# A change to a kernel

A Trainium2 kernel in raw Bass. Each change is traced through the code before it is run; then its result is given, and at the end why.

## The inputs

From the reference program:

~~~python
kernel_name = 'mk_adj_preln_d2_adj_r2_3a23d5'
_drawn_inputs = setup_inputs
def setup_inputs(seed: int=0):
    np.random.seed(seed)
    _w = jnp.asarray
    def _rec_inputs():
        import jax
        import jax.numpy as jnp
        _gk = jax.random.key(seed)
        x = -0.000929 + 1 * jax.random.normal(jax.random.fold_in(_gk, 1), (4096, 128), jnp.float32)
        _a = jax.random.bernoulli(jax.random.fold_in(_gk, 2), 0.00390625, (4096, 4096))
        _a = jnp.logical_or(_a, jnp.eye(4096, dtype=bool))
        _af = _a.astype(jnp.float32)
        adj = _af
        return (x, adj)
    x, adj = _rec_inputs()
    def _L0_gnn_setup():
        import jax, jax.numpy as jnp
        import numpy as np
        N, DIN, DOUT = (4096, 128, 128)
        NEG = -9000000000000000.0
        ALPHA = 0.2
        key = jax.random.key(seed)
        kx, ka, kw, ks, kr = jax.random.split(key, 5)
        X = jax.random.normal(kx, (N, DIN), dtype=jnp.float32)
        A = (jax.random.uniform(ka, (N, N)) < 0.01).astype(jnp.float32)
        A = A.at[jnp.arange(N), jnp.arange(N)].set(1.0)
        lim_w = float(np.sqrt(6.0 / (DIN + DOUT)))
        W = jax.random.uniform(kw, (DOUT, DIN), jnp.float32, -lim_w, lim_w)
        b = jnp.zeros((DOUT,), jnp.float32)
        lim_a = float(np.sqrt(6.0 / (DOUT + 1)))
        a_s = jax.random.uniform(ks, (DOUT, 1), jnp.float32, -lim_a, lim_a)
        a_r = jax.random.uniform(kr, (DOUT, 1), jnp.float32, -lim_a, lim_a)
        return {'X': X, 'A': A, 'W': W, 'b': b, 'a_s': a_s, 'a_r': a_r}
    _L0_gnn_all = _L0_gnn_setup()
    _L0_gnn_in = {k: v for k, v in _L0_gnn_all.items() if k in ('W', 'b', 'a_s', 'a_r')}
    del _L0_gnn_all
    def _L1_gnn_setup():
        import jax, jax.numpy as jnp
        import numpy as np
        N, D = (4096, 128)
        EDGE_PROB = 0.005
        COS_EPS = 1e-08
        key = jax.random.key(seed)
        kx, ka = jax.random.split(key)
        x = jax.random.normal(kx, (N, D), dtype=jnp.float32)
        adj = (jax.random.uniform(ka, (N, N)) < EDGE_PROB).astype(jnp.float32)
        return {'t': jnp.float32(0.0), 'x': x, 'adj': adj, 'alpha': jnp.float32(0.5), 'beta': jnp.float32(1.0)}
    _L1_gnn_all = _L1_gnn_setup()
    _L1_gnn_in = {k: v for k, v in _L1_gnn_all.items() if k in ('t', 'alpha', 'beta')}
    del _L1_gnn_all
    return {'x': x, 'adj': adj, 'L0_gnn_W': _L0_gnn_in['W'], 'L0_gnn_b': _L0_gnn_in['b'], 'L0_gnn_a_s': _L0_gnn_in['a_s'], 'L0_gnn_a_r': _L0_gnn_in['a_r'], 'L1_gnn_t': _L1_gnn_in['t'], 'L1_gnn_alpha': _L1_gnn_in['alpha'], 'L1_gnn_beta': _L1_gnn_in['beta']}
def setup_inputs(seed=0):
    import zlib
    import numpy as np
    out = dict(_drawn_inputs(seed))
    spreads = {'L0_gnn_b': (0.0, 0.1)}
    factors = {}
    for name, (base, spread) in spreads.items():
        noise = np.random.default_rng([zlib.crc32(name.encode()), seed]).standard_normal(out[name].shape)
        drawn = base * np.exp(spread * noise) if base else spread * noise
        out[name] = jnp.asarray(drawn.astype(out[name].dtype))
    for name, factor in factors.items():
        out[name] = (out[name] * factor).astype(out[name].dtype)
    return out
~~~

## The kernel

This version passes the check below. Parts that the changes do not touch are left out, as marked.

~~~python
import math
from collections import namedtuple
from contextlib import ExitStack
from itertools import takewhile
import concourse.bass as bass
from concourse import mybir
ALU = mybir.AluOpType
ACT = mybir.ActivationFunctionType
F32 = mybir.dt.float32
F16 = mybir.dt.float16
BF16 = mybir.dt.bfloat16
U8 = mybir.dt.uint8
U16 = mybir.dt.uint16
F8 = mybir.dt.float8e5
AX = mybir.AxisListType
P = 128
SLOPE = 0.2
LN_EPS = 1e-5
COS_EPS = 1e-8
HN_SCALE = 256.0
DH_SCALE = 1024.0
H_SCALE = 64.0
EDGE = 1.0
EDGE_F8 = 2.0 ** -16
Y_SCALE = 8.0
U32 = mybir.dt.uint32
I32 = mybir.dt.int32
HALVES = 2
P_SCALE = 32768.0
G_SCALE = 16384.0
BELOW = 1.0 - 2.0 ** -11
H_MAX = 11.4
TINY = 1e-30
def gat_then_cosine_diffusion(nc, x, adjT, WT, params, out):
    N, D = x.shape
    T = N // P
    CW = 1024
    C = N // CW
    R = CW // P
    HW = CW // 2
    RH = R // 2
    A = D + 1
    BK = 3
    NT = C * T
    LOADS = 6
    GROUP = 4
    TP = T // 2
    assert D == P and N == C * CW
    assert T * EDGE < 256
    def bank(r):
        return r // BK, (r % BK) * A
    BANKS = [(k, min(BK, R - BK * k)) for k in range((R + BK - 1) // BK)]
    def wait(engine, semaphore, value):
        if not (isinstance(value, int) and value <= 0):
            engine.wait_ge(semaphore, value)
    with ExitStack() as ctx:
        def sb(name, shape, dt=F32):
            return ctx.enter_context(nc.sbuf_tensor(name, shape, dt))
        def sem(name):
            return ctx.enter_context(nc.semaphore(name))
        adj8 = sb("adj8", [P, NT, CW], U8)
        stage = sb("stage", [P, 4, CW])
        cbuf = sb("cbuf", [P, T * A])
        gbuf = sb("gbuf", [P, T, 2 * A], F16)
        res = sb("res", [P, T, D])
        wt = sb("wt", [P, 2, CW])
        degs = sb("degs", [P, 2, HW], U16)
        degb = sb("degb", [P, CW], BF16)
        ident = sb("ident", [P, P])
        ones = sb("ones", [P, P])
        ones16 = sb("ones16", [P, P], F16)
        onesb = sb("onesb", [P, 2], BF16)
        hcol = sb("hcol", [P, R], F16)
        bst = sb("bst", [P, R, 6])
        mv = sb("mv", [P, 2, R, 2])
        pow_in = sb("pow_in", [P, 3, T])
        rstd = sb("rstd", [P, T])
        dis = sb("dis", [P, T])
        invn = sb("invn", [P, T])
        half = sb("half", [P, T])
        nmr = sb("nmr", [P, T])
        ssq = sb("ssq", [P, T])
        disd = sb("disd", [P, T])
        vj = sb("vj", [P, T])
        gj = sb("gj", [P, T])
        rden = sb("rden", [P, R])
        sc = sb("sc", [P, 16])
        (C_RMAX, C_RTOP, C_M8R, C_M2R, C_PBS, C_BAS, C_EMA, C_SIG, C_MSIG,
         C_BSC, C_NB, C_E0, C_AS, C_T, C_BND, C_TAU) = range(16)
        def col(k):
            return sc[:, k:k + 1]
        def halves(words):
            return words.bitcast(F16).rearrange("p (i k) -> p k i", k=HALVES)
        def row(ap, t):
            return ap[:, bass.ds(t, 1), :].squeeze(1)
        def flat(ap):
            return ap.rearrange("p a b -> p (a b)")
        SHIFT = 16
        cb = cbuf[:, SHIFT:SHIFT + N]
        h1 = cbuf[:, SHIFT:SHIFT + N].rearrange("p (t d) -> p t d", d=D)
        hp = cbuf[:, :].bitcast(F16)[:, 0:T * (2 * D + 1)].rearrange("p (t a) -> p t a", a=2 * D + 1)
        late = flat(adj8[:, NT - T:NT, :]).bitcast(F32)
        h0T = late[:, 0:T * D]
        h0 = late[:, T * D:2 * T * D].rearrange("p (t d) -> p t d", d=D)
        wt3 = stage[:, 3, :]
        wk = flat(adj8[:, NT - T - 4:NT - T, :]).bitcast(F32)
        wk2 = flat(adj8[:, NT - T - 8:NT - T - 4, :]).bitcast(F32)
        abs_w, bound, abs_b = (wk2[:, k * P:(k + 1) * P] for k in range(3))
        H32 = flat(adj8[:, NT - T - 25:NT - T - 8, :]).bitcast(F32)[:, 0:T * A].rearrange("p (t a) -> p t a", a=A)
        def c_full(q):
            return stage[:, q % (C - 1), :]
        par_sb = wk[:, 0:4 * P + 4]
        w_sb, as_sb, bc_sb = wk[:, 0:P], wk[:, P:2 * P], wk[:, 2 * P:3 * P]
        ar_as = wk[:, 3 * P:3 * P + 2]
        alpha, beta = wk[:, 3 * P + 2:3 * P + 3], wk[:, 3 * P + 3:3 * P + 4]
        brow = wk[:, 3 * P + 4:4 * P + 5]
        wtr = wk[:, 4 * P + 8:4 * P + 8 + A]
        ws_sb = wk[:, 6 * P:7 * P]
        adj_words = flat(adj8[:, :, :]).bitcast(I32).rearrange("p (n i) -> p n i", i=CW // 4)
        degw = flat(degs[:, :, :]).bitcast(I32).rearrange("p (k i) -> p k i", k=2)
        dh = flat(stage[:, :, :]).bitcast(F16).rearrange("p (t k d) -> p t k d", k=2, d=D)
        yp = flat(stage[:, 0:2, :]).bitcast(F16).rearrange("p (b k i) -> p b k i", b=2, k=2)
        fin = flat(stage[:, 2:4, :])[:, 0:R * A].rearrange("p (r a) -> p r a", a=A)
        hnT = flat(gbuf[:, :, :])[:, 0:2 * N].rearrange("p (k i) -> p k i", k=2)
        hn = flat(degs[:, :, :]).bitcast(F16).rearrange("p (k t d) -> p k t d", k=2, d=D)
        hsum = ident[:, :]
        tot = degb[:, :].bitcast(F32)[:, 0:A]
        hparts = wt[:, 1, :].bitcast(F16).rearrange("p (k t d) -> p k t d", k=2, d=D)
        ps = ctx.enter_context(nc.psum_tensor("ps", [P, 8, 512], F32))
        def area(k):
            return flat(ps[:, 2 * k:2 * k + 2, :])
        def first_bank(c):
            return BK * (c % 2)
        def acc(fb, r, width):
            b, o = bank(r)
            return ps[:, fb + b, o:o + width]
        cbp = area(3)
        D_BANKS = ((0, 1), (2, 6))
        def deg_cols(fb):
            return ps[:, fb + 2, 260:260 + R]
        def accs(fb, k, n):
            return ps[:, fb + k, 0:n * A].rearrange("p (r a) -> p r a", a=A)
        PAIRS = ((1, 0), (2, 0), (2, 1), (3, 0), (3, 1))
        Step = namedtuple("Step", "s c t n kind z o")
        def kind(c, t):
            if (c, t // R) in PAIRS:
                return "X"
            return "S" if (t // R, c) in PAIRS else "P"
        def tiles_of(c):
            turned = [t for t in range(T) if kind(c, t) == "X"]
            made = [t for t in range(T) if kind(c, t) == "S"]
            plain = [t for t in range(T) if kind(c, t) == "P"]
            made = made[:R] + plain + made[R:] if c == 0 else made + plain
            if c == C - 1:
                for k, t in enumerate(made):
                    yield t
                    yield from turned[max(k - LEAD, 0):max(k - LEAD + 1, 0)]
                yield from turned[len(made) - LEAD:]
                return
            for k, t in enumerate(made):
                yield t
                yield from turned[k * len(turned) // len(made):(k + 1) * len(turned) // len(made)]
        LEAD = 3
        STEPS, Z_STEPS, S_STEPS, X_STEPS, P_STEPS = [], [], [], [], []
        for c in range(C):
            for t in tiles_of(c):
                same = {"X": X_STEPS, "S": S_STEPS, "P": P_STEPS}[kind(c, t)]
                st = Step(len(STEPS), c, t, c * T + t, kind(c, t), len(Z_STEPS), len(same))
                STEPS.append(st)
                same.append(st)
                if st.kind != "X":
                    Z_STEPS.append(st)
        assert len(STEPS) == NT
        Q_BUFFERS, U_BUFFERS, MASKS = 3, 5, 3
        U_BUFFER = [o % 3 if o < R else (o - R) % U_BUFFERS for o in range(len(S_STEPS))]
        U_USE = [U_BUFFER[:o + 1].count(b) for o, b in enumerate(U_BUFFER)]
        FEW, X_BUFFERS, MANY = 4, 8, 12
        X_BUFFER = [o % FEW if o < MANY else o % X_BUFFERS for o in range(len(X_STEPS))]
        XM_BUFFER = [st.o % (2 if st.c < C - 1 else 5) for st in X_STEPS]
        X_USE = [X_BUFFER[:o + 1].count(b) for o, b in enumerate(X_BUFFER)]
        def as_half(n, width):
            return flat(adj8[:, n:n + width, :]).bitcast(F16)
        def qbuf(z):
            k = z % Q_BUFFERS
            return wt[:, k, :] if k < 2 else flat(adj8[:, R:R + 4, :]).bitcast(F32)
        def ubuf(o):
            k = (R + 4, R + 8, R + 12, 0, 4)[U_BUFFER[o]]
            return as_half(k, 4).rearrange("p (r k i) -> p r k i", k=2, i=P)
        def blocks(ap):
            return ap.rearrange("p (r i) -> p r i", i=P)
        def before(uses, o):
            return max((a for a in range(o) if uses[a] == uses[o]), default=None)
        first_masks = as_half(T + 2 * R, 2 * R).rearrange("p (o i) -> p o i", o=R)
        def umask(o):
            if o < R:
                return first_masks[:, o, :]
            return as_half(R + 16 + 2 * (o % MASKS), 2)
        def xmask(o):
            k = XM_BUFFER[o]
            return flat(degs[:, :, :]).bitcast(F16) if k == 0 else as_half((T - 2, R + 16, R + 18, R + 20)[k - 1], 2)
        X_PLACES = [T + 2 * R + 4 * k for k in range(4)] + [T + 4 * k for k in range(4)]
        def xbuf(o):
            return as_half(X_PLACES[X_BUFFER[o]], 4).rearrange("p (k i) -> p k i", k=2)
        masks16 = nc.dram_tensor("masks16", [len(S_STEPS) - R, P, CW], F16, kind="Internal").ap()
        scratch = nc.dram_tensor("scratch", [C - 1, R, N, 2 * P], F16, kind="Internal").ap()
        BUFFERS = 3
        EARLY = 4
        def weights(n):
            b = n % BUFFERS
            return wt3 if b == 2 else wt[:, b, :]
        x_loaded = [sem(f"x_loaded{q}") for q in range(C)]
        w_loaded = sem("w_loaded")
        adj_loaded = [sem(f"adj_loaded{s}") for s in range(LOADS)]
        c_placed = sem("c_placed")
        consts_ready = sem("consts_ready")
        pow_asked = sem("pow_asked")
        pow_done = sem("pow_done")
        dve_step = sem("dve_step")
        wprod_ready = sem("wprod_ready")
        wprod_kept = sem("wprod_kept")
        abs_ready = sem("abs_ready")
        l1_psum = sem("l1_psum")
        g_scaled = sem("g_scaled")
        g_step = sem("g_step")
        nmr_ready = sem("nmr_ready")
        h0_ready = [sem(f"h0_ready{q}") for q in range(C)]
        h0T_psum = sem("h0T_psum")
        h0T_ready = sem("h0T_ready")
        H_psum = sem("H_psum")
        H_kept = sem("H_kept")
        s_psum = sem("s_psum")
        rmax_part = sem("rmax_part")
        rmax_row = sem("rmax_row")
        rmax_one = sem("rmax_one")
        rmax_all = sem("rmax_all")
        shift_ready = sem("shift_ready")
        vg_ready = sem("vg_ready")
        first_c = sem("first_c")
        c_step = sem("c_step")
        scal_ready = sem("scal_ready")
        g_ready = sem("g_ready")
        c_ready = sem("c_ready")
        p_ready = sem("p_ready")
        p_used = sem("p_used")
        count_step = sem("count_step")
        degb_ready = sem("degb_ready")
        deg_psum = sem("deg_psum")
        acc_free = sem("acc_free")
        den_ready = sem("den_ready")
        att_scaled = sem("att_scaled")
        att_added = sem("att_added")
        mean_summed = sem("mean_summed")
        var_summed = sem("var_summed")
        h1_ready = sem("h1_ready")
        ssq_ready = sem("ssq_ready")
        dh_hi = sem("dh_hi")
        dh_lo = sem("dh_lo")
        d_psum = [sem(f"d_psum{k}") for k in range(2)]
        d_free = [sem(f"d_free{k}") for k in range(2)]
        d_step = sem("d_step")
        hn_ready = sem("hn_ready")
        hn_split = sem("hn_split")
        hnT_turned = sem("hnT_turned")
        hp_hi = sem("hp_hi")
        hp_ready = sem("hp_ready")
        hsum_ready = sem("hsum_ready")
        tot_psum = sem("tot_psum")
        ne_ready = sem("ne_ready")
        y_whole = sem("y_whole")
        uhi_ready = sem("uhi_ready")
        ulo_ready = sem("ulo_ready")
        u_stored = [sem(f"u_stored{k}") for k in range(U_BUFFERS)]
        masks_loaded = sem("masks_loaded")
        masks_widened = sem("masks_widened")
        umask_loaded = [sem(f"umask_loaded{k}") for k in range(MASKS)]
        xmask_ready = sem("xmask_ready")
        x_turned = [sem(f"x_turned{k}") for k in range(X_BUFFERS)]
        z_ready = sem("z_ready")
        q_ready = sem("q_ready")
        y_ready = sem("y_ready")
        yhi_ready = sem("yhi_ready")
        y_used = sem("y_used")
        sums_ready = sem("sums_ready")
        sums_kept = sem("sums_kept")
        out_ready = sem("out_ready")
        stored = sem("stored")
        xt = x.rearrange("(t p) d -> p t d", p=P)
        ot = out.rearrange("(t p) d -> p t d", p=P)
        at = adjT.rearrange("(t p) (c i) -> c t p i", p=P, i=CW)
        POW_LN0 = [q + 1 for q in range(C)]
        def POW_DIS(c):
            return C + 2 * c + 1
        def POW_LN1(c):
            return C + 2 * c + 2
        POW_NORM = (3 * C + 1, 3 * C + 2)
        FIRST_GROUPS = [(hf, 2 * q + g) for q in range(T // (2 * GROUP)) for hf in range(2) for g in range(2)]
        def last(c):
            return isinstance(c, int) and c == C - 1
        H_BANK = (4, 0, 4, 4)
        TURNS = (0, 2, 1, 3)
        S_AREA = (0, 2, 1, 2)
        LOW_C = (0, 4, 6, 9)
        G_PARTS = [(0, 2), (2, R)] + [(q * R, (q + 1) * R) for q in range(1, C)]
        def wait_loaded(engine, m):
            engine.wait_ge(adj_loaded[m % LOADS], 16 * (m // LOADS + 1))
        block = ctx.enter_context(nc.Block())
        @block.sync
        def _(sp):
            sp.dma_start(par_sb, params).then_inc(w_loaded, 16)
            sp.dma_start(wtr[:, 0:D], WT).then_inc(w_loaded, 16)
            for q in range(C):
                sp.dma_start(res[:, q * R:(q + 1) * R, :], xt[:, q * R:(q + 1) * R, :]).then_inc(x_loaded[q], 16)
            for sub in range(2 * C):
                sp.wait_ge(hn_split, sub + 1)
                for k in range(2):
                    sp.dma_start_transpose(
                        hnT[:, k, sub * HW:(sub + 1) * HW].rearrange("p (t i) -> p t i", i=P),
                        hn[:, k, :, :].rearrange("p t d -> p (t d)")).then_inc(hnT_turned, 16)
            for o, st in enumerate(X_STEPS):
                ct, rows = st.t // R, slice(st.c * CW, (st.c + 1) * CW)
                sources = [a.o for a in S_STEPS if (a.c, a.t // R) == (ct, st.c)]
                if st.t % R == 0:
                    for a in sources:
                        sp.wait_ge(u_stored[U_BUFFER[a]], 16 * U_USE[a])
                if before(X_BUFFER, o) is not None:
                    sp.wait_ge(y_whole, X_STEPS[before(X_BUFFER, o)].s + 1)
                elif X_BUFFER[o] >= FEW:
                    sp.wait_ge(y_used, 2 * T)
                else:
                    sp.wait_ge(y_whole, S_STEPS[2 * o + 1].s + 1)
                sp.dma_start_transpose(xbuf(o), scratch[ct, st.t % R, rows, :]).then_inc(x_turned[X_BUFFER[o]], 16)
            pieces = [(c * R, (c + 1) * R) for c in range(C - 1)] + [(T - R + k * BK, T - R + k * BK + n) for k, n in BANKS]
            for k, (t0, t1) in enumerate(pieces):
                sp.wait_ge(out_ready, k + 1)
                sp.dma_start(ot[:, t0:t1, :], res[:, t0:t1, :]).then_inc(stored, 16)
            sp.wait_ge(stored, 16 * len(pieces))
        @block.gpsimd
        def _(pool):
            pool.memset(ident[:, :], 0.0).then_inc(consts_ready, 1)
            pool.memset(half[:, :], -0.5).then_inc(consts_ready, 1)
            pool.memset(ones[:, :], 1.0).then_inc(consts_ready, 1)
            pool.memset(ones16[:, :], 1.0).then_inc(consts_ready, 1)
            pool.memset(onesb[:, :], 1.0).then_inc(consts_ready, 1)
            pool.memset(hcol[:, :], H_SCALE).then_inc(consts_ready, 1)
            pool.wait_ge(consts_ready, 6)
            pool.affine_select(out=ident[:, :], in_=ident[:, :], compare_op=ALU.not_equal, fill=1.0, base=0,
                               pattern=[[-1, P]], channel_multiplier=1).then_inc(consts_ready, 1)
            def power(answer, dst, src, w):
                pool.wait_ge(pow_asked, answer)
                nc.gpsimd.tensor_tensor(dst[:, w], pow_in[:, src, w], half[:, w], ALU.pow).then_inc(pow_done, 1)
            def load(m):
                if m >= LOADS:
                    pool.wait_ge(adj_loaded[m % LOADS], 16 * (m // LOADS))
                c, t = m // TP, 2 * (m % TP)
                pool.dma_start(adj8[:, 2 * m:2 * m + 2, :],
                               at[c, t:t + 2].rearrange("t p i -> p t i")).then_inc(adj_loaded[m % LOADS], 16)
# ... lines 357 to 366 left out
            def make_G(part, t0, t1):
                product, high = H32[:, t0:t1, 0:D], gbuf[:, t0:t1, 0:D]
                nc.gpsimd.tensor_tensor(product, product, gj[:, t0:t1].unsqueeze(2).broadcast_to([P, t1 - t0, D]),
                                        ALU.mult).then_inc(g_step, 1)
                pool.wait_ge(g_step, 2 * part + 1)
                nc.gpsimd.tensor_copy(high, product).then_inc(g_step, 1)
                pool.wait_ge(g_step, 2 * part + 2)
                nc.gpsimd.tensor_tensor(gbuf[:, t0:t1, A:A + D], product, high, ALU.subtract).then_inc(g_ready, 1)
            def count_edges(c, k):
                m = c * TP + k
                wait_loaded(pool, m)
                if k == 1:
                    wait(pool, degb_ready, c)
                    before = adj_words[:, 2 * m - 2:2 * m, :]
                else:
                    pool.wait_ge(count_step, c * (TP - 1) + k - 1)
                    before = degw
                nc.gpsimd.tensor_tensor(degw, before, adj_words[:, 2 * m:2 * m + 2, :], ALU.add).then_inc(count_step, 1)
            def add_attention(c):
                pool.wait_ge(att_scaled, c + 1)
                w = slice(c * R, (c + 1) * R)
                nc.gpsimd.tensor_tensor(res[:, w, :], res[:, w, :], h1[:, w, :], ALU.add).then_inc(att_added, 1)
            for c in range(C):
                for k in range(TP):
# ... lines 391 to 400 left out
                    if k >= 1:
                        count_edges(c, k)
                    if c >= 1 and k == 4:
                        power(POW_DIS(c - 1), dis, 1, chunk_cols[c - 1])
                    if c >= 1 and k == 6:
                        add_attention(c - 1)
                    if c >= 1 and k == 12:
                        power(POW_LN1(c - 1), rstd, 0, chunk_cols[c - 1])
            power(POW_DIS(C - 1), dis, 1, chunk_cols[C - 1])
# ... lines 410 to 412 left out
            def load_mask(st):
                if st.o >= R + MASKS:
                    pool.wait_ge(y_whole, S_STEPS[st.o - MASKS].s + 1)
                pool.dma_start(umask(st.o), masks16[st.o - R]).then_inc(umask_loaded[st.o % MASKS], 16)
            def store_u(st):
                pool.wait_ge(ulo_ready, st.o + 1)
                pool.dma_start(scratch[st.c, :, st.t * P:(st.t + 1) * P, :].rearrange("r p i -> p r i"),
                               ubuf(st.o).rearrange("p r k i -> p r (k i)")).then_inc(u_stored[U_BUFFER[st.o]], 16)
# ... lines 421 to 431 left out
            for st in S_STEPS:
                store_u(st)
                if st.o == R - 2:
                    pool.wait_ge(masks_widened, 16 * (len(S_STEPS) - R) // 4)
                if R <= st.o + 2 < len(S_STEPS):
                    load_mask(S_STEPS[st.o + 2])
        @block.scalar
        def _(act):
            def normalize(dst, t):
                return nc.scalar.activation(dst, res[:, t, :], ACT.Relu, bias=nmr[:, t:t + 1], scale=rstd[:, t:t + 1])
# ... lines 442 to 449 left out
            def norm0(q):
                act.wait_ge(nmr_ready, q + 1)
                for t in range(q * R, (q + 1) * R):
                    ins = normalize(h0[:, t, :], t)
                ins.then_inc(h0_ready[q], 1)
            def keep_h0T(q):
                k = TURNS.index(q)
                act.wait_ge(h0T_psum, k + 1)
                nc.scalar.activation(h0T[:, q * CW:(q + 1) * CW], area(k % 2), ACT.Copy).then_inc(h0T_ready, 1)
# ... lines 459 to 463 left out
            def c_rectify(q, landed):
                act.wait_ge(s_psum, landed)
                if q == C - 1:
                    act.wait_ge(c_ready, 2)
                nc.scalar.activation(c_full(q), area(S_AREA[q]), ACT.Relu, bias=col(C_PBS),
                                     scale=1 - SLOPE).then_inc(c_step, 1)
            def c_exp(q):
                act.wait_ge(c_step, LOW_C[q] - 2)
                nc.scalar.activation(c_full(q), c_full(q), ACT.Exp, scale=-1.0).then_inc(c_step, 1)
                act.wait_ge(c_step, LOW_C[q] - 1)
                nc.scalar.activation(halves(cb[:, q * CW:(q + 1) * CW])[:, 1, :], c_full(q), ACT.Copy,
                                     scale=P_SCALE * BELOW).then_inc(c_step, 1)
            def place_c(q):
                act.wait_ge(c_ready, q + 2)
                wait(act, p_ready, q * T)
                nc.scalar.activation(cbp, cb[:, q * CW:(q + 1) * CW], ACT.Copy).then_inc(c_placed, 1)
# ... lines 480 to 505 left out
            def norm1(c, rows=range(R)):
                act.wait_ge(nmr_ready, 3 + c)
                for r in rows:
                    ins = normalize(h1[:, c * R + r, :], c * R + r)
                if R - 1 in rows:
                    ins.then_inc(h1_ready, 1)
            def dis_h(q, rows=range(R)):
                act.wait_ge(pow_done, POW_DIS(q))
                for r in rows:
                    t = q * R + r
                    ins = nc.scalar.activation(dh[:, t, 0, :], h1[:, t, :], ACT.Copy, scale=dis[:, t:t + 1])
                if R - 1 in rows:
                    ins.then_inc(dh_hi, 1)
            def squares(q):
                act.wait_ge(h1_ready, q + 1)
                if q == C - 1:
                    act.wait_ge(ssq_ready, q)
                for t in range(R):
                    squared = dh[:, q * R + t, 1, :] if q < C - 1 else area(2)[:, t * D:(t + 1) * D]
                    ins = nc.scalar.activation(squared, h1[:, q * R + t, :], ACT.Square,
                                               accum_out=ssq[:, q * R + t:q * R + t + 1])
                ins.then_inc(ssq_ready, 1)
            def scale_attention(c):
                act.wait_ge(den_ready, c + 1)
                for r in range(R):
                    ins = nc.scalar.activation(h1[:, c * R + r, :], acc(first_bank(c), r, D), ACT.Copy,
                                               scale=rden[:, r:r + 1])
                ins.then_inc(att_scaled, 1)
            def row_sums(c):
                act.wait_ge(att_added, c + 1)
                for r in range(R):
                    ins = nc.scalar.activation(h1[:, c * R + r, :], res[:, c * R + r, :], ACT.Copy, scale=-1.0 / D,
                                               accum_out=mv[:, 0, r, 0:1])
                ins.then_inc(mean_summed, 1)
                act.wait_ge(mean_summed, c + 1)
                for r in range(R):
                    ins = nc.scalar.activation(h1[:, c * R + r, :], res[:, c * R + r, :], ACT.Square,
                                               bias=mv[:, 0, r, 0:1], accum_out=mv[:, 0, r, 1:2])
                ins.then_inc(var_summed, 1)
# ... lines 545 to 556 left out
            def make_hn(c, hf):
                wait(act, hnT_turned, 32 * (2 * c + hf))
                for t in range(RH):
                    tile = c * R + hf * RH + t
                    ins = nc.scalar.activation(hn[:, 0, t, :], row(h1, tile), ACT.Copy, scale=invn[:, tile:tile + 1])
                ins.then_inc(hn_ready, 1)
            def high_hp(c):
                wait(act, hp_ready, c)
                nc.scalar.activation(hparts[:, 0, :, :], h1[:, bass.ds(c * R, R), :], ACT.Copy,
                                     scale=H_SCALE).then_inc(hp_hi, 1)
            def beside_diffusion(c, hf):
                make_hn(c, hf)
                if hf == 0:
                    high_hp(c - 1)
                if hf == 1 and last(c):
                    high_hp(c)
            norm1(C - 1)
# ... lines 574 to 584 left out
            def expo(z):
                act.wait_ge(z_ready, z + 1)
                if z == 1:
                    act.wait_ge(hp_ready, C)
                if z >= Q_BUFFERS:
                    prior = Z_STEPS[z - Q_BUFFERS]
                    if prior.kind == "S":
                        act.wait_ge(ulo_ready, prior.o + 1)
                    else:
                        act.wait_ge(y_whole, prior.s + 1)
                nc.scalar.activation(qbuf(z), area(z % 2), ACT.Exp, bias=col(C_NB), scale=col(C_BSC)).then_inc(q_ready, 1)
            def y_high(st):
                act.wait_ge(y_ready, st.o + 1)
                wait(act, y_used, st.s - 1)
                nc.scalar.activation(yp[:, st.s % 2, 0, :], qbuf(st.z), ACT.Copy).then_inc(yhi_ready, 1)
            def u_high(st):
                act.wait_ge(q_ready, st.z + 1)
                if before(U_BUFFER, st.o) is not None:
                    act.wait_ge(u_stored[U_BUFFER[st.o]], 16 * (U_USE[st.o] - 1))
                    act.wait_ge(y_whole, S_STEPS[before(U_BUFFER, st.o)].s + 1)
                elif st.o >= R:
                    act.wait_ge(y_ready, R)
                nc.scalar.activation(ubuf(st.o)[:, :, 0, :], blocks(qbuf(st.z)), ACT.Identity,
                                     bias=col(C_T)).then_inc(uhi_ready, 1)
            def widen_edges(st):
                if before(XM_BUFFER, st.o) is not None:
                    act.wait_ge(y_whole, X_STEPS[before(XM_BUFFER, st.o)].s + 1)
                elif XM_BUFFER[st.o] >= 2:
                    act.wait_ge(y_whole, S_STEPS[-1].s + 1)
                nc.scalar.activation(xmask(st.o), adj8[:, st.n, :], ACT.Copy).then_inc(xmask_ready, 1)
            def keep_sums(c):
                wait(act, out_ready, c)
                for k, n in BANKS:
                    if k < len(BANKS) - 1:
                        act.wait_ge(sums_ready, c * (len(BANKS) - 1) + k + 1)
                    else:
                        act.wait_ge(y_used, (c + 1) * T)
                    nc.scalar.activation(fin[:, k * BK:k * BK + n, :], accs(4, k, n), ACT.Copy).then_inc(sums_kept, 1)
            act.wait_ge(ne_ready, 1)
            for st in STEPS:
                if st.kind == "X":
                    continue
                expo(st.z)
                if st.z >= 1 and Z_STEPS[st.z - 1].kind == "P":
                    y_high(Z_STEPS[st.z - 1])
                if st.kind == "S":
                    u_high(st)
                for follower in takewhile(lambda a: a.kind == "X", STEPS[st.s + 1:]):
                    widen_edges(follower)
                if st.z >= 1 and st.c >= 1 and Z_STEPS[st.z - 1].s == st.c * T:
                    keep_sums(st.c - 1)
            if Z_STEPS[-1].kind == "P":
                y_high(Z_STEPS[-1])
        @block.tensor
        def _(pe):
# ... lines 640 to 646 left out
            def keep_clock(n, b):
                for _ in range(n):
                    pe.matmul(ps[:, b, 0:P], ones16[:, :], ones16[:, :], start=True, stop=True)
            def turn_h0(q):
                pe.wait_ge(h0_ready[q], 1)
                k = TURNS.index(q)
                wait(pe, h0T_ready, k - 1)
                for t in range(R):
                    mm = pe.transpose(area(k % 2)[:, t * P:(t + 1) * P], h0[:, q * R + t, :], ident[:, :])
                mm.then_inc(h0T_psum, 1)
# ... lines 657 to 670 left out
            def scores(q, parts=range(CW // 512)):
                for f in parts:
                    mm = pe.matmul(ps[:, 2 * S_AREA[q] + f, :], ws_sb,
                                   h0T[:, q * CW + f * 512:q * CW + (f + 1) * 512], start=True, stop=True)
                if CW // 512 - 1 in parts:
                    mm.then_inc(s_psum, 1)
# ... lines 677 to 699 left out
            def attend(c, k, k0=0):
                fb = first_bank(c)
                for t in (2 * k, 2 * k + 1):
# ... lines 703 to 705 left out
                    G = row(gbuf, 2 * k0 + t)
                    for r in range(R):
                        w = slice(r * P, (r + 1) * P)
                        pe.matmul(acc(fb, r, A), high[:, w], G[:, 0:A],
                                  start=t == 0 and isinstance(k0, int) and r % BK == 0, stop=False,
                                  skip_group_check=True)
                        pe.matmul(acc(fb, r, A), high[:, w], G[:, A:2 * A], start=False, stop=False,
# ... lines 713 to 716 left out
            def attend_three(c, k, k0=0):
                for m in range(k, k + 3):
                    attend(c, m, k0)
            def degrees(c):
                pe.wait_ge(degb_ready, c + 1)
                for r in range(R):
                    mm = pe.matmul(deg_cols(first_bank(c))[:, r:r + 1], degb[:, r * P:(r + 1) * P], onesb[:, 0:1],
                                   start=r == 0, stop=r == R - 1, skip_group_check=True)
                mm.then_inc(deg_psum, 1)
            for c in range(C):
                if c == 0:
# ... lines 728 to 733 left out
                    for q in range(2, C):
                        pe.wait_ge(g_ready, q + 1)
                        attend_three(0, 4 + 3 * (q - 2))
                        if q == C - 1:
                            pe.wait_ge(c_step, 2)
                            scores(q)
                    pe.wait_ge(g_ready, len(G_PARTS))
                    done = 4 + 3 * (C - 2)
                else:
# ... lines 743 to 757 left out
            def diffuse(c, hf, t):
                if t % R == 0:
                    pe.wait_ge(dh_lo, t // R + 1)
                edges = adj8[:, c * T + t, hf * HW:(hf + 1) * HW].bitcast(F8)
                for r in range(RH):
                    mm = pe.matmul(ps[:, D_BANKS[hf][r // 2], (r % 2) * 2 * D:(r % 2 + 1) * 2 * D],
                                   edges[:, r * P:(r + 1) * P], dh[:, t, :, :].rearrange("p k d -> p (k d)"),
                                   start=t == 0 and r % 2 == 0, stop=t == T - 1, skip_group_check=True)
                if t == T - 1:
                    mm.then_inc(d_psum[hf], 1)
            def diffuse_half(c, hf):
                pe.wait_ge(d_free[hf], c)
                for t in range(T):
                    diffuse(c, hf, t)
# ... lines 772 to 778 left out
            def cosine(st):
                z = st.z
                wait(pe, q_ready, z - 1)
                if z < 2:
                    pe.wait_ge(d_free[z], C)
                for a, b in ((0, 0), (0, 1), (1, 0)):
                    for f in range(CW // 512):
                        mm = pe.matmul(ps[:, 2 * (z % 2) + f, :], hnT[:, a, st.t * P:(st.t + 1) * P],
                                       hnT[:, b, st.c * CW + f * 512:st.c * CW + (f + 1) * 512],
                                       start=(a, b) == (0, 0), stop=a == 1, skip_group_check=True)
                mm.then_inc(z_ready, 1)
            def weigh(st):
                first, last = st.s % T == 0, st.s % T == T - 1
                pe.wait_ge(y_whole, st.s + 1)
                for r in range(R):
                    if first and r % BK == 0:
                        wait(pe, sums_kept, ((st.c - 1) * len(BANKS) + r // BK + 1) if st.c >= 1 else 0)
                    hi, lo = (yp[:, st.s % 2, k, r * P:(r + 1) * P] for k in range(2))
                    pe.matmul(acc(4, r, A), hi, hp[:, st.t, 0:A], start=first and r % BK == 0, stop=False,
                              skip_group_check=True)
                    pe.matmul(acc(4, r, D), hi, hp[:, st.t, A:A + D], start=False, stop=False, skip_group_check=True)
                    mm = pe.matmul(acc(4, r, A), lo, hp[:, st.t, 0:A], start=False, stop=False, skip_group_check=True)
                    if last and r % BK == BK - 1:
                        mm.then_inc(sums_ready, 1)
                mm.then_inc(y_used, 1)
            def weigh_two(one, two):
                pe.wait_ge(y_whole, two.s + 1)
                for k, n in BANKS:
                    for st in (one, two):
                        for r in range(k * BK, k * BK + n):
# ... lines 809 to 813 left out
                            mm = pe.matmul(acc(4, r, A), lo, hp[:, st.t, 0:A], start=False, stop=False,
                                           skip_group_check=True)
                    if k < len(BANKS) - 1:
                        mm.then_inc(sums_ready, 1)
                mm.then_inc(y_used, 2)
            AHEAD = 3
# ... lines 820 to 826 left out
            for st in STEPS:
                if st.kind != "X" and st.z + AHEAD < len(Z_STEPS):
                    cosine(Z_STEPS[st.z + AHEAD])
                if st.s < NT - 2:
# ... lines 831 to 833 left out
        def _(dve):
            class Chain:
                def __init__(self, semaphore, base=0):
                    self.semaphore, self.base, self.k = semaphore, base, 0
                def link(self, ins):
                    self.k += 1
                    ins.then_inc(self.semaphore, 1)
                    dve.wait_ge(self.semaphore, self.base + self.k)
            pro = Chain(dve_step)
            def row_stats(c, rows):
                for t in rows:
                    ins = nc.vector.bn_stats(bst[:, t, :], res[:, c * R + t, :])
                pro.link(ins)
            def ask_rstd(c, m=0):
                for t in range(R):
                    ins = nc.vector.bn_aggr(mv[:, m, t, :], bst[:, t, :])
                pro.link(ins)
                nc.vector.tensor_scalar(pow_in[:, 0, c * R:(c + 1) * R], mv[:, m, :, 1], LN_EPS, None,
                                        ALU.add).then_inc(pow_asked, 1)
            def statistics(c, m=0):
                row_stats(c, range(R))
                ask_rstd(c, m)
            def ask_rstd_sums(c):
                dve.wait_ge(var_summed, c + 1)
                nc.vector.tensor_scalar(pow_in[:, 0, c * R:(c + 1) * R], mv[:, 0, :, 1], 1.0 / D, LN_EPS,
                                        ALU.mult, ALU.add).then_inc(pow_asked, 1)
            def mean_shift(c, answer, m=0, sign=-1.0):
                dve.wait_ge(pow_done, answer)
                w = slice(c * R, (c + 1) * R)
                nc.vector.scalar_tensor_tensor(out=nmr[:, w], in0=mv[:, m, :, 0], scalar=sign, in1=rstd[:, w],
                                               op0=ALU.mult, op1=ALU.mult).then_inc(nmr_ready, 1)
            def center(q, m):
                w = slice(q * R, (q + 1) * R)
                pro.link(nc.vector.tensor_tensor(h0[:, w, :], res[:, w, :],
                                                 mv[:, m, :, 0:1].broadcast_to([P, R, D]), ALU.subtract))
            def norm0(q):
                dve.wait_ge(pow_done, POW_LN0[q])
                w = slice(q * R, (q + 1) * R)
                nc.vector.scalar_tensor_tensor(
                    out=h0[:, w, :], in0=h0[:, w, :], scalar=0.0, in1=rstd[:, w].unsqueeze(2).broadcast_to([P, R, D]),
                    op0=ALU.max, op1=ALU.mult).then_inc(h0_ready[q], 1)
            def keep_H(q):
                dve.wait_ge(H_psum, TURNS.index(q) + 1)
                for k, n in BANKS:
                    t0 = q * R + k * BK
                    ins = nc.vector.tensor_tensor(H32[:, t0:t0 + n, :], accs(H_BANK[q], k, n),
                                                  brow.unsqueeze(1).broadcast_to([P, n, A]), ALU.add)
                ins.then_inc(H_kept, 1)
# ... lines 882 to 924 left out
            def keep_last(k, n):
                t0 = (C - 1) * R + k * BK
                return nc.vector.tensor_tensor(H32[:, t0:t0 + n, 0:D], accs(H_BANK[-1], k, n)[:, :, 0:D],
                                               brow[:, 0:D].unsqueeze(1).broadcast_to([P, n, D]), ALU.add)
# ... lines 929 to 939 left out
            def weigh_ones():
                dve.wait_ge(vg_ready, 2)
                pro.link(nc.vector.tensor_scalar(gbuf[:, :, D], gj[:, :], G_SCALE, None, ALU.mult))
                pro.link(nc.vector.scalar_tensor_tensor(out=gbuf[:, :, A + D], in0=gj[:, :], scalar=G_SCALE,
                                                        in1=gbuf[:, :, D], op0=ALU.mult, op1=ALU.subtract))
                nc.vector.tensor_scalar(gj[:, :], gj[:, :], col(C_TAU), G_SCALE, ALU.mult,
                                        ALU.mult).then_inc(g_scaled, 1)
            def pack_v():
                dve.wait_ge(vg_ready, 1)
                pro.link(nc.vector.tensor_scalar(halves(disd[:, :])[:, 1, :], vj[:, :], P_SCALE * BELOW, None, ALU.mult))
                pro.link(nc.vector.scalar_tensor_tensor(out=halves(disd[:, :])[:, 0, :], in0=vj[:, :], scalar=P_SCALE,
                                                        in1=halves(disd[:, :])[:, 1, :], op0=ALU.mult,
                                                        op1=ALU.subtract))
# ... lines 953 to 965 left out
            def low_c(q):
                dve.wait_ge(c_step, LOW_C[q])
                words = halves(cb[:, q * CW:(q + 1) * CW])
                nc.vector.scalar_tensor_tensor(out=words[:, 0, :], in0=c_full(q), scalar=P_SCALE, in1=words[:, 1, :],
                                               op0=ALU.mult, op1=ALU.subtract).then_inc(c_ready, 1)
            def edge_weights(c, t):
                n = c * T + t
                wait_loaded(dve, n // 2)
                wait(dve, p_used, n + 1 - BUFFERS)
                nc.vector.scalar_tensor_tensor(out=weights(n), in0=cbp,
                                               scalar=disd[:, t:t + 1], in1=adj8[:, n, :],
                                               op0=ALU.max, op1=ALU.mult).then_inc(p_ready, 1)
            def sum_counts(c):
                dve.wait_ge(count_step, (c + 1) * (TP - 1))
                wait(dve, deg_psum, c)
                even, odd = (degs[:, k, :].bitcast(U8) for k in range(2))
                nc.vector.tensor_tensor(degb[:, :], even, odd, ALU.add).then_inc(degb_ready, 1)
            def edge_pair(c, k):
                edge_weights(c, 2 * k)
                edge_weights(c, 2 * k + 1)
            def edge_pairs(c, done, until=TP):
                for k in range(done, until):
                    edge_pair(c, k)
            def ask_dis(c):
                dve.wait_ge(deg_psum, c + 1)
                nc.vector.tensor_scalar(pow_in[:, 1, c * R:(c + 1) * R], deg_cols(first_bank(c)), EDGE,
                                        1.0 / (EDGE * DH_SCALE ** 2), ALU.max, ALU.mult).then_inc(pow_asked, 1)
            def invert_den(c):
                dve.wait_ge(p_used, (c + 1) * T)
                dve.wait_ge(deg_psum, c + 1)
                for k, n in BANKS:
                    ins = nc.vector.reciprocal(rden[:, k * BK:k * BK + n], accs(first_bank(c), k, n)[:, :, D])
                pro.link(ins)
                ins = nc.vector.tensor_scalar(rden[:, :], rden[:, :], col(C_BND), None, ALU.mult)
                if c < C - 1:
                    ins.then_inc(den_ready, 1)
                else:
                    pro.link(ins)
            def add_attention(c, rows):
                fb = first_bank(c)
                for r in rows:
                    dst = res[:, c * R + r, :]
                    ins = nc.vector.scalar_tensor_tensor(out=dst, in0=acc(fb, r, D), scalar=rden[:, r:r + 1], in1=dst,
                                                         op0=ALU.mult, op1=ALU.add)
                if R - 1 in rows:
                    ins.then_inc(acc_free, 1)
            def dis_h_low(q, rows=range(R)):
                dve.wait_ge(dh_hi, q + 1)
                for t in rows:
                    t += q * R
                    ins = nc.vector.scalar_tensor_tensor(out=dh[:, t, 1, :], in0=h1[:, t, :], scalar=dis[:, t:t + 1],
                                                         in1=dh[:, t, 0, :], op0=ALU.mult, op1=ALU.subtract)
                if R - 1 in rows:
                    ins.then_inc(dh_lo, 1)
# ... lines 1020 to 1050 left out
            def take_diffusion(chain, c, hf, part):
                dve.wait_ge(d_psum[hf], c + 1)
                for r in range(RH):
                    tile = c * R + hf * RH + r
                    o = (r % 2) * 2 * D + part * D
                    ins = nc.vector.scalar_tensor_tensor(
                        out=row(res, tile), in0=ps[:, D_BANKS[hf][r // 2], o:o + D], scalar=disd[:, bass.ds(tile, 1)],
                        in1=row(res, tile), op0=ALU.mult, op1=ALU.add)
                if part:
                    chain.link(ins)
                else:
                    ins.then_inc(d_free[hf], 1)
            def split_hn(c, hf):
                dve.wait_ge(hn_ready, 2 * c + hf + 1)
                for t in range(RH):
                    tile = c * R + hf * RH + t
                    ins = nc.vector.scalar_tensor_tensor(out=hn[:, 1, t, :], in0=row(h1, tile),
                                                         scalar=invn[:, bass.ds(tile, 1)], in1=hn[:, 0, t, :],
                                                         op0=ALU.mult, op1=ALU.subtract)
                ins.then_inc(hn_split, 1)
            def drop_h1(chain, c):
                w = bass.ds(c * R, R)
                chain.link(nc.vector.scalar_tensor_tensor(out=res[:, w, :], in0=h1[:, w, :], scalar=col(C_MSIG),
                                                          in1=res[:, w, :], op0=ALU.mult, op1=ALU.add))
            def split_h1(chain, c):
                w = bass.ds(c * R, R)
                dve.wait_ge(hp_hi, c + 1)
                chain.link(nc.vector.scalar_tensor_tensor(out=hparts[:, 1, :, :], in0=h1[:, w, :], scalar=H_SCALE,
                                                          in1=hparts[:, 0, :, :], op0=ALU.mult, op1=ALU.subtract))
            def place_hp(c):
                w = bass.ds(c * R, R)
                nc.vector.tensor_copy(hp[:, w, D], hcol[:, :])
                nc.vector.tensor_copy(hp[:, w, 0:D], hparts[:, 0, :, :])
                nc.vector.tensor_copy(hp[:, w, A:A + D], hparts[:, 1, :, :]).then_inc(hp_ready, 1)
            def beside_diffusion(chain, c, hf):
                split_hn(c, hf)
                take_diffusion(chain, c - 1 + hf, 1 - hf, 1)
                take_diffusion(chain, c - 1 + hf, 1 - hf, 0)
                if hf == 0:
                    drop_h1(chain, c)
                if hf == 0 or last(c):
                    split_h1(chain, c if hf else c - 1)
                    place_hp(c if hf else c - 1)
            def ask_norms(which, w):
                dve.wait_ge(ssq_ready, C - 1 + which)
                nc.vector.tensor_scalar(pow_in[:, 2, w], ssq[:, w], COS_EPS ** 2, 1.0 / HN_SCALE ** 2,
                                        ALU.max, ALU.mult).then_inc(pow_asked, 1)
# ... lines 1098 to 1127 left out
            def mask(st):
                dve.wait_ge(q_ready, st.z + 1)
                nc.vector.scalar_tensor_tensor(out=qbuf(st.z), in0=qbuf(st.z), scalar=col(C_E0), in1=adj8[:, st.n, :],
                                               op0=ALU.subtract, op1=ALU.mult).then_inc(y_ready, 1)
            def y_low(st):
                dve.wait_ge(y_ready, st.o + 1)
                dve.wait_ge(yhi_ready, st.o + 1)
                nc.vector.tensor_tensor(yp[:, st.s % 2, 1, :], qbuf(st.z), yp[:, st.s % 2, 0, :],
                                        ALU.subtract).then_inc(y_whole, 1)
            def u_low(st):
                dve.wait_ge(uhi_ready, st.o + 1)
                nc.vector.scalar_tensor_tensor(out=ubuf(st.o)[:, :, 1, :], in0=blocks(qbuf(st.z)), scalar=col(C_E0),
                                               in1=ubuf(st.o)[:, :, 0, :], op0=ALU.subtract,
                                               op1=ALU.subtract).then_inc(ulo_ready, 1)
            def mask_u(st):
                wait(dve, y_used, st.s - 1)
                dve.wait_ge(ulo_ready, st.o + 1)
                if st.o < R:
                    dve.wait_ge(masks_loaded, 16)
                else:
                    dve.wait_ge(umask_loaded[st.o % MASKS], 16 * len(range(R + (st.o - R) % MASKS, st.o + 1, MASKS)))
                nc.vector.tensor_tensor(yp[:, st.s % 2, :, :].rearrange("p k (r i) -> p r k i", i=P), ubuf(st.o),
                                        blocks(umask(st.o)).unsqueeze(2).broadcast_to([P, R, 2, P]),
                                        ALU.mult).then_inc(y_whole, 1)
            def mask_x(st):
                wait(dve, y_used, st.s - 1)
                dve.wait_ge(x_turned[X_BUFFER[st.o]], 16 * X_USE[st.o])
                dve.wait_ge(xmask_ready, st.o + 1)
                nc.vector.tensor_tensor(yp[:, st.s % 2, :, :], xbuf(st.o),
                                        xmask(st.o).unsqueeze(1).broadcast_to([P, 2, CW]), ALU.mult).then_inc(y_whole, 1)
            def first_op(st):
                if st.kind == "P":
                    mask(st)
                else:
                    u_low(st)
            def second_op(st):
                if st.kind == "P":
                    y_low(st)
                elif st.kind == "S":
                    mask_u(st)
                else:
                    mask_x(st)
            def finish_bank(c, k, n):
                if k < len(BANKS) - 1:
                    dve.wait_ge(sums_ready, c * (len(BANKS) - 1) + k + 1)
                else:
                    dve.wait_ge(y_used, (c + 1) * T)
                rows, part = slice(k * BK, k * BK + n), fin[:, k * BK:k * BK + n, :]
                pro.link(nc.vector.tensor_tensor(part, accs(4, k, n), tot[:, :].unsqueeze(1).broadcast_to([P, n, A]),
                                                 ALU.add))
                pro.link(nc.vector.reciprocal(rden[:, rows], part[:, :, D]))
                pro.link(nc.vector.tensor_scalar(rden[:, rows], rden[:, rows], col(C_SIG), None, ALU.mult))
                finish(c, range(k * BK, k * BK + n))
            def add_tot(c, rows):
                dve.wait_ge(sums_kept, (c + 1) * len(BANKS))
                w = slice(rows[0], rows[-1] + 1)
                pro.link(nc.vector.tensor_tensor(fin[:, w, :], fin[:, w, :],
                                                 tot[:, :].unsqueeze(1).broadcast_to([P, len(rows), A]), ALU.add))
            def invert_sums():
                pro.link(nc.vector.reciprocal(rden[:, :], fin[:, :, D]))
                pro.link(nc.vector.tensor_scalar(rden[:, :], rden[:, :], col(C_SIG), None, ALU.mult))
            def finish(c, rows):
                for r in rows:
                    dst = res[:, c * R + r, :]
                    ins = nc.vector.scalar_tensor_tensor(out=dst, in0=fin[:, r, 0:D], scalar=rden[:, r:r + 1],
                                                         in1=dst, op0=ALU.mult, op1=ALU.add)
                if R - 1 in rows or c == C - 1:
                    ins.then_inc(out_ready, 1)
# ... lines 1196 to 1198 left out
            for st in STEPS:
                if st.kind != "X" and st.z + 1 < len(Z_STEPS):
                    first_op(Z_STEPS[st.z + 1])
                second_op(st)
# ... lines 1203 to 1221 left out
def kernel(**inputs):
# ... lines 1223 to 1229 left out
    W = _np.asarray(inputs["L0_gnn_W"])
# ... lines 1231 to 1239 left out
    args = [nc.dram_tensor(k, v.shape, _mybir.dt.from_np(v.dtype), kind="ExternalInput").ap()
            for k, v in arrays.items()]
    args.append(nc.dram_tensor("out", x.shape, _mybir.dt.from_np(x.dtype), kind="ExternalOutput").ap())
# ... lines 1243 to 1246 left out
~~~

## The check

Each version is built for the chip and then run in the instruction-level simulator with its race detector on. The run must end, and the outputs must be finite and agree with the reference within bounds. A version can fail by a data race, a semaphore race, a deadlock, NaN or inf, wrong values, a read of memory that it has not written, or a refusal by the build. The simulator fills memory that was never written with NaN and refuses most reads of bytes that still belong to an earlier tile. The race detector takes semaphore waits and drains, with what follows from them, as order. Queue order serves between TensorE's matmuls and transposes, except in the row-tile case below; on another engine it does not order a compute instruction's write after an earlier compute instruction's read, whatever the distance. It also counts as data races, when nothing orders them, two engines on one PSUM bank and 32-partition quadrant, reads included; two matmuls from different row tiles of one tiling mode into one bank and quadrant; and two Pool instructions in which different Q7 cores both read or both write the same 16 partitions, the cores being counted from each operand's start partition. A wait on an engine's compute instruction covers its earlier compute instructions. Most reads of SBUF or PSUM bytes last written under another tensor's name are refused, padding included.

## Change 1, to the kernel above

~~~diff
--- before.py
+++ after.py
@@ -140,7 +140,7 @@
             return ps[:, fb + 2, 260:260 + R]
         def accs(fb, k, n):
             return ps[:, fb + k, 0:n * A].rearrange("p (r a) -> p r a", a=A)
-        PAIRS = ((1, 0), (2, 0), (2, 1), (3, 0), (3, 1))
+        PAIRS = ((1, 0), (2, 0), (2, 1), (3, 0), (3, 1), (3, 2))
         Step = namedtuple("Step", "s c t n kind z o")
         def kind(c, t):
             if (c, t // R) in PAIRS:
~~~

### Trace

1. The diff has one hunk. `PAIRS` gains `(3, 2)`. Through `kind`, tiles t=16..23 of chunk 3 turn from P to X, and tiles t=24..31 of chunk 2 turn from P to S. Touched by derivation: `STEPS`, `Z_STEPS`, `S_STEPS`, `X_STEPS`, `P_STEPS`, `scratch`, `masks16`, `U_BUFFER`, `X_BUFFER`, `XM_BUFFER`, and all waits built from them.

2. Counts, with R=8, T=32, C=4. S: 24 (c=0) + 16 (c=1) + 8 (c=2) = 48, formerly 40. X: 8+16+24 = 48, formerly 40. P: 8 per chunk = 32, formerly 48. Z_STEPS: 80. The sum 48+48+32 = 128 = NT, so the assert holds if `tiles_of(3)` yields all tiles. There `made` has 8 plain tiles and `turned` has 24. For k=0..7 the slices `turned[max(k-3,0):max(k-2,0)]` give turned[0:5], then `turned[5:]` gives 19. That makes 8+24 = 32.

3. Does `scratch` have room and a writer? Its first dim is C-1 = 3. The new S steps write `scratch[2, :, t*P:(t+1)*P, :]` for t=24..31, rows 3072..4095. The new X steps read `scratch[2, st.t % R, 3072:4096, :]`. At t=16 (o=40), `sources` lists S o=40..47 and SP waits on each `u_stored`; later transposes follow on the same queue after that wait. Bytes and order agree.

4. `masks16` grows to 40 entries. The wait `16 * (len(S_STEPS) - R) // 4` becomes 160, ten DMAs of 16. The loop issuing them is left out, so its grouping is not judged. New masks o=40..47 are contiguous tiles 24..31 of chunk 2.

5. Are overlays in `adj8` still safe? New X steps read slots 112..119. `umask`, `ubuf` and `qbuf` lie in slots 0..29, and `xbuf` in 32..63. `xmask` buffers 2..4 share slots 24..29 with `umask`, but first use waits for `y_whole` of `S_STEPS[-1]`, which is now in chunk 2 and still ahead of chunk 3. `XM_BUFFER` uses only 0 and 1 before chunk 3. No overlap remains.

6. Chunk 2 now runs S,X,S,X,... for its eight S tiles. `u_high` of o=40 uses buffer 32%5=2; its waits name o=35's store and mask, both from chunk 1. That is satisfied by earlier work.

7. Chunk 3 order by s: P24 96, P25 97, P26 98, P27 99, X o=24 100, P28 101, X25 102, P29 103, X26 104, P30 105, X27 106, P31 107, X28 108, then X29..X47 at 109..127. Can ScalarE widen masks in this order? At each non-X step it runs `expo`, then `y_high(Z_STEPS[st.z - 1])`, then `widen_edges` for every follower given by `takewhile`. P28 has one follower, which is small. P31 has twenty: o=28..47.

8. P31's iteration: `y_high` is issued for P30 only. P31's own `y_high` comes after the loop, at `if Z_STEPS[-1].kind == "P"`. Buffers are o%5. o=28 has buffer 3, no prior use, and waits only for the last S. o=29 waits on o=24 (`y_whole` 101), o=30 on o=25 (103), o=31 on o=26 (105), o=32 on o=27 (107). All those steps precede 107, so they can pass. o=33 has buffer 3 and its prior use is o=28 at s=108, so ScalarE waits for `y_whole` >= 109.

9. Who raises it? `y_whole` rises once per step in VectorE order. Step 107 is `y_low(P31)`, which waits `yhi_ready` >= 32 (P31 is P o=31). Only 31 `y_high` instructions have been issued; the 32nd sits behind the blocked widening on ScalarE. VectorE therefore stops with `y_whole` = 107, and ScalarE waits for 109. Neither can move.

10. Could the old order show the same? It had 16 plain and 16 turned tiles, so the last P had followers turned[12:16], four X steps. Four fit in five buffers with every prior use before the last P. The new twenty followers break exactly that margin.

11. Does anything else release it? Only `y_high` increments `yhi_ready`, and both calls are printed. `weigh_two` and the TensorE tail are partly left out, but they cannot increment that count. No printed access met earlier is unordered.

12. Forecast: the cycle between ScalarE's `widen_edges` for o=33 and VectorE's `y_low` for step 107 holds on every schedule. It should stop the run near the end of chunk 3, with no earlier race seen.

Verdict before the run: it deadlocks (chance of passing: 2 in 100).

### Result

The version deadlocked.

~~~text
DeadlockException: Deadlock detected!
simulate(): machine quiescent with 55 timeline(s) still parked — deadlock:
  core 0 I-10882: parked on SemWait { wait: SyncWait { sync_type: semaphore, id: 196, ant_name: Some("yhi_ready"), wait_mode: sem_ge_imm, wait_value: Some(32), wait_reg: None }, receive_overhead_ns: 7 }
  core 0 I-11013: parked on SemWait { wait: SyncWait { sync_type: semaphore, id: 96, ant_name: Some("barrier_Pool_Activation_PE_DVE_SP_gather"), wait_mode: sem_ge_imm, wait_value: Some(4), wait_reg: None }, receive_overhead_ns: 8 }
  core 0 I-1737: parked on SemWait { wait: SyncWait { sync_type: semaphore, id: 171, ant_name: Some("y_whole"), wait_mode: sem_ge_imm, wait_value: Some(109), wait_reg: None }, receive_overhead_ns: 8 }
[cut]
~~~

## Trying a fix

Steps 8 and 9 found this fault: I-1737 waits for `y_whole` 109, I-10882 for `yhi_ready` 32; the list is cut. The repair must issue P31's `y_high` before its twenty followers are widened; moving the call keeps the added pair and the five mask buffers.

~~~diff
--- before.py
+++ after.py
@@ -630,10 +630,10 @@
                 if st.kind == "S":
                     u_high(st)
+                elif st is Z_STEPS[-1]:
+                    y_high(st)
                 for follower in takewhile(lambda a: a.kind == "X", STEPS[st.s + 1:]):
                     widen_edges(follower)
                 if st.z >= 1 and st.c >= 1 and Z_STEPS[st.z - 1].s == st.c * T:
                     keep_sums(st.c - 1)
-            if Z_STEPS[-1].kind == "P":
-                y_high(Z_STEPS[-1])
         @block.tensor
         def _(pe):
~~~

The moved `y_high` needs `y_ready` 32, raised by a mask issued during P30's step, and `y_used` 106, which covers steps up to 105. P30's own `y_high` precedes it, so no new cycle appears. Steps 107 and 108 can then complete and release o=33. The remaining risk is the left-out loop that fills `masks16`, and the left-out tail of chunk 3, which the deadlock may have hidden. Chance of passing: 86 in 100.

The patched version passed the check.

The run confirms that, with the last P's `y_high` ahead of the followers, the added pair completes under the check; the patched version was not run on a chip. It does not test the patch's two edits apart: with the old tail call kept, `y_high` would be issued twice. The patch cures the fault and keeps the whole change. The word "must" before the patch is too strict: o=28..32 wait for nothing past step 106, so a `y_high` for P31 issued just ahead of the widening of o=33 would break the cycle too.

## Why change 1 failed

The rule comes from the code's in-order waits: an instruction that raises a count has to be issued ahead of any wait, on the same engine, that can pass only after that count. In the passing kernel four X steps follow the last P, and their prior buffer users all precede it. A chip would likely hang too (not run), since the Trainium skill's "Debugging Trainium Hangs" lists unsatisfiable semaphore waits as a usual cause of hangs.

The trace in hindsight. The trace's verdict was right, by the real cause; steps 8 and 9 decided it. Step 5 is false where it says that `umask`, `ubuf` and `qbuf` "lie in slots 0..29" and "No overlap remains": for o < 8 `umask` is `first_masks`, slots 48..63, which the first four `xbuf` places share. The wait on `S_STEPS[2 * o + 1]` guards that reuse. The slip did not touch the verdict. Step 12 places the stop "near the end of chunk 3", but s=107 is the twelfth of that chunk's 32 steps, with twenty still to come. Step 4 left the `masks16` loading grouping open because its lines are left out; the patched version settles that it works under the check with the new pair. No second fault was named, and none showed once the cycle was gone.

To carry over. When a change alters how many steps of one kind follow the last step of another, count the followers against the buffers they rotate through, and check whether a producer's deferred final instruction sits behind their reuse waits on the same engine.
